# A change to a kernel

A Trainium2 kernel in Tile for eight cores. Each change is traced through the code before it is run; then its result is given, and at the end why.

## The inputs

From the reference program:

~~~python
kernel_name = 'mk_cond_resid_d1_seqx_r2_f433bc'
~~~

The reference program's inputs, by name, type and shape, before any split over the cores:

~~~text
x: bfloat16 [16, 512, 512]
cond_1024: bfloat16 [16, 512]
L0_cond_position: bfloat16 [512, 8, 2]
L0_cond_mod_w: bfloat16 [512, 1536]
L0_cond_mod_b: bfloat16 [1536]
L0_cond_w_qkv: bfloat16 [512, 1536]
L0_cond_w_out: bfloat16 [512, 512]
L0_cond_q_norm_w: bfloat16 [32]
L0_cond_k_norm_w: bfloat16 [32]
~~~

## The kernel

This version passes the check below.

~~~python
import concourse.bass as bass
import concourse.tile as tile
from concourse import mybir
from concourse.masks import make_identity
BF, F16, F32 = mybir.dt.bfloat16, mybir.dt.float16, mybir.dt.float32
ALU = mybir.AluOpType
ACTF = mybir.ActivationFunctionType
AX = mybir.AxisListType
EPS = 1e-6
MS = 1.0
MESH = ("core_a", "core_b", "hbm")
def input_shard_spec():
    return {"x": (MESH, None, None), "cond_1024": (MESH, None)}
def kernel(tc, ins, outs):
    nc = tc.nc
    x, cond = ins["x"], ins["cond_1024"]
    pos, mod_w, mod_b = ins["L0_cond_position"], ins["L0_cond_mod_w"], ins["L0_cond_mod_b"]
    w_qkv, w_out = ins["L0_cond_w_qkv"], ins["L0_cond_w_out"]
    qnw, knw = ins["L0_cond_q_norm_w"], ins["L0_cond_k_norm_w"]
    out = outs[0]
    groups = [list(range(8))]
    import contextlib
    with contextlib.ExitStack() as es:
        const = es.enter_context(tc.sbuf_pool(name="const", bufs=1))
        work = es.enter_context(tc.sbuf_pool(name="work", bufs=2))
        rp = es.enter_context(tc.sbuf_pool(name="rp", bufs=3))
        big = es.enter_context(tc.sbuf_pool(name="big", bufs=2))
        ps_g = es.enter_context(tc.psum_pool(name="ps_g", bufs=2))
        ps_s = es.enter_context(tc.psum_pool(name="ps_s", bufs=2))
        ps_t = es.enter_context(tc.psum_pool(name="ps_t", bufs=2))
        nc.scalar.preload_act_table_set("natural_log_exp_and_others")
        c_sb = const.tile([2, 512], BF, name="c_sb")
        nc.sync.dma_start(out=c_sb[:], in_=cond[:, :])
        wrow = const.tile([1, 64], BF, name="wrow")
        nc.scalar.dma_start(out=wrow[:, 0:32], in_=qnw[:].unsqueeze(0))
        nc.scalar.dma_start(out=wrow[:, 32:64], in_=knw[:].unsqueeze(0))
        x_sb = [const.tile([128, 4, 512], BF, name=f"x_sb{b}") for b in range(2)]
        nc.sync.dma_start(out=x_sb[0][:], in_=x[0].rearrange("(t p) d -> p t d", p=128))
        pos_sb = const.tile([128, 4, 8, 2], BF, name="pos_sb")
        nc.scalar.dma_start(out=pos_sb[:], in_=pos.rearrange("(t p) j c -> p t j c", p=128))
        mb_sb = const.tile([1, 1536], BF, name="mb_sb")
        nc.scalar.dma_start(out=mb_sb[:], in_=mod_b[:].unsqueeze(0))
        wq_v = w_qkv.rearrange("(k p) c -> p k c", p=128)
        mw_v = mod_w.rearrange("(k p) c -> p k c", p=128)
        wq_sb = [const.tile([128, 4, 2, 256], BF, name=f"wq_sb{h}") for h in range(2)]
        mw_ss = const.tile([128, 4, 1024], BF, name="mw_ss")
        mw_g = const.tile([128, 4, 512], BF, name="mw_g")
        wv_sb = const.tile([128, 4, 512], BF, name="wv_sb")
        wo_sb = const.tile([128, 4, 512], BF, name="wo_sb")
        for qk in range(2):
            nc.scalar.dma_start(out=wq_sb[0][:, :, qk, :], in_=wq_v[:, :, qk * 512:qk * 512 + 256])
        nc.sync.dma_start(out=mw_ss[:], in_=mw_v[:, :, 0:1024])
        nc.sync.dma_start(out=wv_sb[:], in_=wq_v[:, :, 1024:1536])
        for qk in range(2):
            nc.scalar.dma_start(out=wq_sb[1][:, :, qk, :], in_=wq_v[:, :, qk * 512 + 256:qk * 512 + 512])
        nc.sync.dma_start(out=x_sb[1][:], in_=x[1].rearrange("(t p) d -> p t d", p=128))
        nc.sync.dma_start(out=mw_g[:], in_=mw_v[:, :, 1024:1536])
        nc.sync.dma_start(out=wo_sb[:], in_=w_out.rearrange("(k p) c -> p k c", p=128))
        ident = const.tile([128, 128], F16, name="ident")
        make_identity(nc, ident[:])
        ones2 = const.tile([1, 128], BF, name="ones2")
        nc.vector.memset(ones2[:], 1.0)
        onesf = const.tile([1, 2], F16, name="onesf")
        nc.vector.memset(onesf[:], 1.0)
        eps_t = const.tile([128, 1], F32, name="eps_t")
        nc.vector.memset(eps_t[:], EPS)
        qkr = [const.tile([128, 2, 2, 64, 8], F16, name=f"qkr{t}") for t in range(4)]
        for t in range(4):
            nc.gpsimd.memset(qkr[t][:, :, :, 32:64, :].rearrange("p h i e m -> p (h i) (e m)"), 0.0)
            nc.gpsimd.memset(qkr[t][:, :, :, 32, 4:8], MS)
        vaug = [const.tile([128, 4, 16, 33], F16, name=f"vaug{b}") for b in range(2)]
        for b in range(2):
            nc.gpsimd.memset(vaug[b][:, :, :, 32:33], 1.0)
        w_ps = ps_g.tile([128, 2, 32], F32, name="g")
        nc.tensor.matmul(w_ps[:], lhsT=ones2[:], rhs=wrow[:].rearrange("o (a e) -> o a e", a=2), start=True, stop=True)
        wt = const.tile([128, 2, 32], F32, name="wt")
        nc.vector.tensor_scalar_mul(wt[:, 0, :], w_ps[:, 0, :], 32 ** -0.5)
        nc.vector.tensor_copy(wt[:, 1, :], w_ps[:, 1, :])
        ss = const.tile([128, 8, 2], F32, name="ss")
        sT = const.tile([128, 4, 2], F16, name="sT")
        def mod_path():
            cT_ps = ps_g.tile([128, 4, 2], F32, name="g")
            for k in range(4):
                nc.tensor.matmul(cT_ps[:, k, :], lhsT=c_sb[:, k * 128:(k + 1) * 128], rhs=ident[0:2, 0:2], start=True, stop=True)
            cT = const.tile([128, 8], F32, name="cT")
            nc.vector.tensor_copy(cT[:], cT_ps[:].rearrange("p k b -> p (k b)"))
            e_c = const.tile([128, 8], F32, name="e_c")
            nc.scalar.activation(out=e_c[:], in_=cT[:], func=ACTF.Exp, scale=-1.0)
            nc.vector.tensor_scalar_add(e_c[:], e_c[:], 1.0)
            nc.vector.reciprocal(e_c[:], e_c[:])
            nc.vector.tensor_mul(sT[:].rearrange("p k b -> p (k b)"), e_c[:], cT[:])
        def mod_ss():
            ss_ps = ps_g.tile([128, 8, 2], F32, name="g")
            for c in range(8):
                for k in range(4):
                    nc.tensor.matmul(ss_ps[:, c, :], lhsT=mw_ss[:, k, c * 128:(c + 1) * 128], rhs=sT[:, k, :], start=(k == 0), stop=False)
                nc.tensor.matmul(ss_ps[:, c, :], lhsT=mb_sb[:, c * 128:(c + 1) * 128], rhs=onesf[:], start=False, stop=True)
            nc.vector.tensor_copy(ss[:, 0:4, :], ss_ps[:, 0:4, :])
            nc.vector.tensor_scalar_add(ss[:, 4:8, :], ss_ps[:, 4:8, :], 1.0)
        CA = const.tile([128, 4, 32, 16], F16, name="CA")
        SB = const.tile([128, 4, 16, 16], F16, name="SB")
        cas = const.tile([128, 4, 2, 32], F32, name="cas")
        sbs = const.tile([128, 4, 2, 16], F32, name="sbs")
        wn = const.tile([128, 2, 8], F32, name="wn")
        def tables():
            nc.vector.tensor_scalar_mul(wn[:], wt[:, :, 1:16:2], -1.0)
            for qk in range(2):
                for r in range(2):
                    cosb = pos_sb[:, :, :, 0]
                    sinb = pos_sb[:, :, :, 1]
                    wb = wt[:, qk, r:16:2].unsqueeze(1).to_broadcast([128, 4, 8])
                    nc.vector.tensor_mul(cas[:, :, qk, r:16:2], cosb, wb)
                    wb2 = (wn[:, qk, :] if r == 0 else wt[:, qk, 0:16:2]).unsqueeze(1).to_broadcast([128, 4, 8])
                    nc.vector.tensor_mul(sbs[:, :, qk, r:16:2], sinb, wb2)
                nc.gpsimd.tensor_copy(cas[:, :, qk, 16:32], wt[:, qk, 16:32].unsqueeze(1).to_broadcast([128, 4, 16]))
            for t in range(4):
                for qk in range(2):
                    nc.gpsimd.tensor_copy(CA[:, t].rearrange("p e (i m) -> p e i m", i=2)[:, :, :, qk * 4:qk * 4 + 4],
                                          cas[:, t, qk, :].unsqueeze(2).unsqueeze(3).to_broadcast([128, 32, 2, 4]))
                    nc.gpsimd.tensor_copy(SB[:, t].rearrange("p e (i m) -> p e i m", i=2)[:, :, :, qk * 4:qk * 4 + 4],
                                          sbs[:, t, qk, :].unsqueeze(2).unsqueeze(3).to_broadcast([128, 16, 2, 4]))
        V, G = nc.vector, nc.gpsimd
        wc = [const.tile([128, 4, 32, 2, 8], F16, name=f"wc{h}") for h in range(2)]
        wm = [const.tile([128, 4, 16], F32, name=f"wm{h}") for h in range(2)]
        def center_mean(h):
            for qk in range(2):
                V.tensor_reduce(out=wm[h][:, :, qk * 8:qk * 8 + 8], in_=wq_sb[h][:, :, qk, :].rearrange("p k (n e) -> p k n e", e=32), op=ALU.add, axis=AX.X)
                yield
            V.tensor_scalar_mul(wm[h][:], wm[h][:], 1.0 / 32)
        def center_sub(h, k, eng):
            eng.tensor_tensor(
                out=wc[h][:, k],
                in0=wq_sb[h][:, k].rearrange("p a c -> p (a c)").rearrange("p (m i e) -> p e i m", i=2, e=32),
                in1=wm[h][:, k, :].rearrange("p (m i) -> p i m", i=2).unsqueeze(1).to_broadcast([128, 32, 2, 8]),
                op=ALU.subtract)
        def center1():
            yield from center_mean(1)
            for k in range(4):
                center_sub(1, k, G)
            yield
        hT = [const.tile([128, 4, 512], F16, name=f"hT{b}") for b in range(2)]
        LNS = {}
        def ln_stats(b):
            mv = work.tile([128, 4, 2], F32, name="mv")
            for t in range(4):
                st = work.tile([128, 6], F32, name="bst")
                V.bn_stats(out=st[:], in_=x_sb[b][:, t, :])
                V.bn_aggr(out=mv[:, t, :], in_=st[:])
                if t % 2:
                    yield
            rs = work.tile([128, 4], F32, name="rs")
            nc.scalar.activation(out=rs[:], in_=mv[:, :, 1], func=ACTF.Ln, bias=eps_t[:])
            nc.scalar.activation(out=rs[:], in_=rs[:], func=ACTF.Exp, scale=-0.5)
            LNS[b] = (mv, rs)
        def ln_xn(b, eng):
            mv, rs = LNS[b]
            xn = work.tile([128, 4, 512], F16, name="xn", bufs=1)
            for t in range(4):
                eng.tensor_scalar(out=xn[:, t, :], in0=x_sb[b][:, t, :], scalar1=mv[:, t, 0:1], scalar2=rs[:, t:t + 1], op0=ALU.subtract, op1=ALU.mult)
            LNS[b] = xn
        def ln_hT(b, act_ks):
            xn = LNS[b]
            for k in range(4):
                tp = ps_g.tile([128, 512], F16, name="g")
                for t in range(4):
                    nc.tensor.transpose(tp[:, t * 128:(t + 1) * 128], xn[:, t, k * 128:(k + 1) * 128], ident[:])
                if k in act_ks:
                    nc.scalar.activation(out=hT[b][:, k, :], in_=tp[:], func=ACTF.Identity, scale=ss[:, 4 + k, b:b + 1], bias=ss[:, k, b:b + 1])
                else:
                    V.tensor_scalar(out=hT[b][:, k, :], in0=tp[:], scalar1=ss[:, 4 + k, b:b + 1], scalar2=ss[:, k, b:b + 1], op0=ALU.mult, op1=ALU.add)
                yield
        def ln1():
            yield from ln_stats(1)
            yield
            ln_xn(1, G)
            yield
        def qk_rope(b, t, h, eng, gap=2):
            ps = ps_g.tile([128, 512], F32, name="g")
            for k in range(4):
                nc.tensor.matmul(ps[:], lhsT=hT[b][:, k, t * 128:(t + 1) * 128], rhs=wc[h][:, k].rearrange("p e a n -> p (e a n)"), start=(k == 0), stop=(k == 3))
            qf = rp.tile([128, 32, 16], F16, name="qf")
            nc.scalar.copy(out=qf[:].rearrange("p e n -> p (e n)"), in_=ps[:])
            sq = rp.tile([128, 32, 16], BF, name="sq")
            nc.scalar.activation(out=sq[:].rearrange("p e n -> p (e n)"), in_=ps[:], func=ACTF.Square)
            t1 = rp.tile([128, 32, 16], F16, name="t1")
            t2 = rp.tile([128, 8, 2, 16], F16, name="t2")
            sbv = SB[:, t].rearrange("p (j r) n -> p j r n", r=2)
            qv = qf[:, 0:16, :].rearrange("p (j r) n -> p j r n", r=2)
            def rot():
                eng.tensor_mul(t1[:], qf[:], CA[:, t])
                for r in range(2):
                    eng.tensor_mul(t2[:, :, r, :], qv[:, :, 1 - r, :], sbv[:, :, r, :])
            def rot2():
                eng.tensor_add(t1[:, 0:16, :], t1[:, 0:16, :], t2[:].rearrange("p j r n -> p (j r) n"))
            for _ in range(gap):
                yield
            rot()
            var = rp.tile([128, 16], F32, name="var")
            V.tensor_reduce(out=var[:], in_=sq[:].rearrange("p e n -> p n e"), op=ALU.add, axis=AX.X)
            rot2()
            for _ in range(gap):
                yield
            rstd = rp.tile([128, 16], F16, name="rstd")
            lnv = rp.tile([128, 16], F32, name="lnv")
            nc.scalar.activation(out=lnv[:], in_=var[:], func=ACTF.Ln, bias=eps_t[:], scale=1.0 / 32)
            nc.scalar.activation(out=rstd[:], in_=lnv[:], func=ACTF.Exp, scale=-0.5)
            yield
            eng.tensor_mul(qkr[t][:, h, :, 0:32, :], t1[:].rearrange("p e (i m) -> p i e m", i=2),
                           rstd[:].rearrange("p (i m) -> p i m", i=2).unsqueeze(2).to_broadcast([128, 2, 32, 8]))
            yield
        QK = {}
        def qk_T(b, h):
            for pp in range(2):
                for qk in range(2):
                    tl = big.tile([128, 2, 512], F16, name=f"T{h}{qk}{pp}")
                    tp = ps_g.tile([128, 2, 512], F16, name="g")
                    for i in range(2):
                        m = qk * 4 + pp * 2 + i
                        for t in range(4):
                            nc.tensor.transpose(
                                tp[:, i, t * 128:(t + 1) * 128],
                                qkr[t][:, h].rearrange("p i e m -> p (i e) m")[:, :, m],
                                ident[:])
                    V.tensor_copy(tl[:], tp[:])
                    for i in range(2):
                        QK[b, qk, h * 4 + pp * 2 + i] = (tl, i)
                    yield
        def v_proj(b):
            for t in range(4):
                ps = ps_g.tile([128, 512], F32, name="g")
                for k in range(4):
                    nc.tensor.matmul(ps[:], lhsT=hT[b][:, k, t * 128:(t + 1) * 128], rhs=wv_sb[:, k, :], start=(k == 0), stop=(k == 3))
                nc.scalar.copy(out=vaug[b][:, t, :, 0:32], in_=ps[:].rearrange("p (h e) -> p h e", e=32))
                yield
        wob = [const.tile([128, 4, 512], F16, name=f"wob{b}") for b in range(2)]
        def gate(b):
            srep = work.tile([128, 4, 128], F16, name="srep", bufs=1)
            G.tensor_copy(srep[:], sT[:, :, b:b + 1].to_broadcast([128, 4, 128]))
            yield
            ps = ps_g.tile([128, 512], F32, name="g")
            for k in range(4):
                nc.tensor.matmul(ps[:], lhsT=srep[:, k, :], rhs=mw_g[:, k, :], start=(k == 0), stop=False)
            nc.tensor.matmul(ps[:], lhsT=ones2[:], rhs=mb_sb[:, 1024:1536], start=False, stop=True)
            g = work.tile([128, 512], F32, name="gate", bufs=1)
            nc.scalar.copy(out=g[:], in_=ps[:])
            for k in range(4):
                G.tensor_mul(wob[b][:, k, :], wo_sb[:, k, :], g[:])
            yield
        osb = [const.tile([128, 4, 512], F16, name=f"osb{b}") for b in range(2)]
        class Unit:
            def __init__(self, b, pr, qts):
                self.b, self.pr, self.qts = b, pr, qts
                self.nq = len(qts)
                self.q0, self.W = qts[0] * 128, len(qts) * 128
                self.g = 512 // self.W
            def S(self, j):
                if j == 0:
                    (self.qT, self.qi), (self.kT, self.ki) = QK[self.b, 0, self.pr], QK[self.b, 1, self.pr]
                    self.nm = rp.tile([128, 2, self.nq], F16, name=f"nm{self.nq}")
                qt = self.qts[j]
                s = ps_s.tile([128, 2, 512], F32, name="s")
                for i in range(2):
                    r = slice(64 * i, 64 * i + 64)
                    nc.tensor.matmul(s[:, i, :], lhsT=self.qT[r, self.qi, qt * 128:(qt + 1) * 128], rhs=self.kT[r, self.ki, :], start=True, stop=True)
                V.tensor_reduce(out=self.nm[:, :, j], in_=s[:], op=ALU.max, axis=AX.X, negate=True)
            def M(self):
                nq = self.nq
                mp = ps_g.tile([2 * nq, 128], F16, name="g")
                nc.tensor.transpose(mp[:], self.nm[:].rearrange("p i j -> p (i j)"), ident[:])
                mr = rp.tile([2 * nq, 128], F16, name=f"mr{nq}")
                nc.scalar.copy(out=mr[:], in_=mp[:])
                for i in range(2):
                    nc.sync.dma_start(out=self.qT[64 * i + 32:64 * i + 33, self.qi, self.q0:self.q0 + self.W].rearrange("o (j p) -> o j p", p=128), in_=mr[i * nq:(i + 1) * nq, :])
            def E(self, n):
                g, W, q0 = self.g, self.W, self.q0
                if n == 0:
                    self.PT = work.tile([128, 4, 2, 512], F16, name="PT")
                k0 = n * g
                for i in range(2):
                    r = slice(64 * i, 64 * i + 64)
                    st = ps_t.tile([128, g, W], F32, name="st")
                    for u in range(g):
                        nc.tensor.matmul(st[:, u, :], lhsT=self.kT[r, self.ki, (k0 + u) * 128:(k0 + u + 1) * 128], rhs=self.qT[r, self.qi, q0:q0 + W], start=True, stop=True)
                    nc.scalar.activation(out=self.PT[:, k0:k0 + g, i, 0:W], in_=st[:], func=ACTF.Exp)
            def PV(self):
                nq = self.nq
                o = ps_g.tile([128, nq, 2, 33], F32, name="g")
                for j in range(nq):
                    for i in range(2):
                        for kt in range(4):
                            nc.tensor.matmul(o[:, j, i, :], lhsT=self.PT[:, kt, i, j * 128:(j + 1) * 128], rhs=vaug[self.b][:, kt, self.pr * 2 + i, :], start=(kt == 0), stop=(kt == 3))
                rr = rp.tile([128, nq, 2], F32, name=f"rr{nq}")
                V.reciprocal(rr[:], o[:, :, :, 32])
                V.tensor_tensor(
                    out=osb[self.b][:, self.qts[0]:self.qts[0] + nq, self.pr * 64:self.pr * 64 + 64].rearrange("p t (i e) -> p t i e", i=2),
                    in0=o[:, :, :, 0:32], in1=rr[:].unsqueeze(3).to_broadcast([128, nq, 2, 32]), op=ALU.mult)
        def finish(b, qts):
            nq = len(qts)
            y = work.tile([128, nq, 512], BF, name=f"y{nq}", bufs=1)
            for j, t in enumerate(qts):
                tp = ps_g.tile([128, 4, 128], F16, name="g")
                for k in range(4):
                    nc.tensor.transpose(tp[:, k, :], osb[b][:, t, k * 128:(k + 1) * 128], ident[:])
                oT = work.tile([128, 4, 128], F16, name="oT")
                V.tensor_copy(oT[:], tp[:])
                yield
                ps = ps_g.tile([128, 512], F32, name="g")
                for k in range(4):
                    nc.tensor.matmul(ps[:], lhsT=oT[:, k, :], rhs=wob[b][:, k, :], start=(k == 0), stop=(k == 3))
                V.tensor_tensor(out=y[:, j, :], in0=ps[:], in1=x_sb[b][:, t, :], op=ALU.add)
                yield
            ev = big.tile([128, 8, nq, 512], BF, name="ev", bufs=1)
            with tc.collective(replica_groups=groups, shared_outs=[ev[:]], sems=1) as cc:
                (recv,) = cc.sems
                inc = cc.remote_dma_broadcast_einops(ev[:], y[:], remote_sem=recv, repeat="R p t f -> S p R t f")
                cc.wait_inc(recv, inc, acquire=[ev[:]])
            q0 = qts[0] * 128
            for j in range(nq):
                nc.sync.dma_start(
                    out=out[:, q0 + j * 128:q0 + (j + 1) * 128, :].rearrange("(r b) p d -> p b r d", b=2)[:, b],
                    in_=ev[:, :, j, :])
        ALL = [0, 1, 2, 3]
        def run(*gens):
            gens = list(gens)
            while gens:
                for g in list(gens):
                    if next(g, "end") == "end":
                        gens.remove(g)
        def chain(*gens):
            for g in gens:
                yield from g
        def stagger(*gens):
            live = []
            gens = list(gens)
            while gens or live:
                if gens:
                    live.append(gens.pop(0))
                for g in list(live):
                    if next(g, "end") == "end":
                        live.remove(g)
                yield
        def every(k, *gens):
            live, gens, n = [], list(gens), 0
            while gens or live:
                if gens and n % k == 0:
                    live.append(gens.pop(0))
                n += 1
                for g in list(live):
                    if next(g, "end") == "end":
                        live.remove(g)
                yield
        def delay(n, gen):
            for _ in range(n):
                yield
            yield from gen
        units = [Unit(0, pr, ALL) for pr in range(8)]
        for qts in ([0, 1], [2], [3]):
            units += [Unit(1, pr, qts) for pr in range(8)]
        fills = {
            0: lambda: chain(every(2, *[qk_rope(0, t, 1, G) for t in range(4)]), qk_T(0, 1)),
            1: lambda: chain(ln1(), delay(2, ln_hT(1, (0, 1, 2, 3)))),
            19: lambda: gate(0),
            12: lambda: chain(every(3, *[qk_rope(1, t, 0, G) for t in range(4)]), qk_T(1, 0)),
            22: lambda: chain(every(2, *[qk_rope(1, t, 1, V if t == 3 else G) for t in range(4)]), qk_T(1, 1)),
            34: lambda: v_proj(1),
            42: lambda: chain(finish(0, [0, 1]), gate(1), finish(0, [2, 3])),
        }
        ET = mybir.EngineType
        with tc.manual_schedule(engines={ET.PE, ET.Activation, ET.DVE}):
            mod_path()
            run(ln_stats(0))
            tables()
            ln_xn(0, V)
            mod_ss()
            run(center_mean(0), ln_hT(0, (1, 3)))
            for k in range(4):
                center_sub(0, k, G if k == 3 else V)
            run(every(1, *[qk_rope(0, t, 0, G if t == 1 else V, gap=1) for t in range(4)]), delay(2, center1()))
            qt0 = qk_T(0, 0)
            next(qt0)
            next(qt0)
            run(delay(1, qt0), v_proj(0))
            idx = 0
            sched = {}
            for u, un in enumerate(units):
                for j in range(un.nq):
                    sched.setdefault(idx, [[], [], [], []])[3].append(lambda un=un, j=j: un.S(j))
                    idx += 1
                last = idx - 1
                nE = 4 // un.g
                sched.setdefault(last + 2, [[], [], [], []])[0].append(lambda un=un: un.M())
                for n in range(nE):
                    sched.setdefault(last + 4 + n * un.nq // nE, [[], [], [], []])[2].append(lambda un=un, n=n: un.E(n))
                pvi = last + 4 + un.nq + 1
                sched.setdefault(pvi, [[], [], [], []])[1].append(lambda un=un, u=u: (un.PV(), done.append(u)))
            done = []
            live = []
            fin = {15: [0, 1], 23: [2], 31: [3]}
            for i in range(max(sched) + 1):
                if i in fills:
                    live.append(fills[i]())
                for grp in [sched.get(i, [[], [], [], []])[q] for q in (0, 3, 1, 2)]:
                    for f in grp:
                        f()
                for u in [u for u in fin if u in done]:
                    live.append(finish(1, fin.pop(u)))
                for g in list(live):
                    if next(g, "end") == "end":
                        live.remove(g)
            run(*live)
~~~

## The check

Each version is built for the chip and then run in the instruction-level simulator with its race detector on. The run must end, and the outputs must be finite and agree with the reference within bounds. A version can fail by a data race, a semaphore race, a deadlock, NaN or inf, wrong values, a read of memory that it has not written, or a refusal by the build. The simulator fills memory that was never written with NaN and refuses most reads of bytes that still belong to an earlier tile. Tile gives a tile its slot at its first write; tiles of one tag take their slots in the order in which the code first writes them, while other ready work may be reordered; a deadlock over slots is found when the kernel is built.

## Change 1, to the kernel above

~~~diff
--- before.py
+++ after.py
@@ -42,7 +42,8 @@
         nc.scalar.dma_start(out=mb_sb[:], in_=mod_b[:].unsqueeze(0))
         wq_v = w_qkv.rearrange("(k p) c -> p k c", p=128)
         mw_v = mod_w.rearrange("(k p) c -> p k c", p=128)
-        wq_sb = [const.tile([128, 4, 2, 256], BF, name=f"wq_sb{h}") for h in range(2)]
+        wq_all = const.tile([128, 2, 4, 2, 256], BF, name="wq_all")
+        wq_sb = [wq_all[:, h] for h in range(2)]
         mw_ss = const.tile([128, 4, 1024], BF, name="mw_ss")
         mw_g = const.tile([128, 4, 512], BF, name="mw_g")
         wv_sb = const.tile([128, 4, 512], BF, name="wv_sb")
@@ -71,11 +72,12 @@
         vaug = [const.tile([128, 4, 16, 33], F16, name=f"vaug{b}") for b in range(2)]
         for b in range(2):
             nc.gpsimd.memset(vaug[b][:, :, :, 32:33], 1.0)
-        w_ps = ps_g.tile([128, 2, 32], F32, name="g")
-        nc.tensor.matmul(w_ps[:], lhsT=ones2[:], rhs=wrow[:].rearrange("o (a e) -> o a e", a=2), start=True, stop=True)
         wt = const.tile([128, 2, 32], F32, name="wt")
-        nc.vector.tensor_scalar_mul(wt[:, 0, :], w_ps[:, 0, :], 32 ** -0.5)
-        nc.vector.tensor_copy(wt[:, 1, :], w_ps[:, 1, :])
+        def w_rep():
+            w_ps = ps_g.tile([128, 2, 32], F32, name="g")
+            nc.tensor.matmul(w_ps[:], lhsT=ones2[:], rhs=wrow[:].rearrange("o (a e) -> o a e", a=2), start=True, stop=True)
+            nc.vector.tensor_scalar_mul(wt[:, 0, :], w_ps[:, 0, :], 32 ** -0.5)
+            nc.vector.tensor_copy(wt[:, 1, :], w_ps[:, 1, :])
         ss = const.tile([128, 8, 2], F32, name="ss")
         sT = const.tile([128, 4, 2], F16, name="sT")
         def mod_path():
@@ -142,12 +144,13 @@
         LNS = {}
         def ln_stats(b):
             mv = work.tile([128, 4, 2], F32, name="mv")
+            st = work.tile([128, 4, 6], F32, name="bst")
             for t in range(4):
-                st = work.tile([128, 6], F32, name="bst")
-                V.bn_stats(out=st[:], in_=x_sb[b][:, t, :])
-                V.bn_aggr(out=mv[:, t, :], in_=st[:])
+                V.bn_stats(out=st[:, t, :], in_=x_sb[b][:, t, :])
                 if t % 2:
                     yield
+            for t in range(4):
+                V.bn_aggr(out=mv[:, t, :], in_=st[:, t, :])
             rs = work.tile([128, 4], F32, name="rs")
             nc.scalar.activation(out=rs[:], in_=mv[:, :, 1], func=ACTF.Ln, bias=eps_t[:])
             nc.scalar.activation(out=rs[:], in_=rs[:], func=ACTF.Exp, scale=-0.5)
@@ -155,7 +158,13 @@
         def ln_xn(b, eng):
             mv, rs = LNS[b]
             xn = work.tile([128, 4, 512], F16, name="xn", bufs=1)
+            if eng is V:
+                nmr = work.tile([128, 4], F32, name="nmr")
+                V.scalar_tensor_tensor(out=nmr[:], in0=mv[:, :, 0], scalar=-1.0, in1=rs[:], op0=ALU.mult, op1=ALU.mult)
             for t in range(4):
+                if eng is V and t in (1, 3):
+                    nc.scalar.activation(out=xn[:, t, :], in_=x_sb[b][:, t, :], func=ACTF.Identity, scale=rs[:, t:t + 1], bias=nmr[:, t:t + 1])
+                    continue
                 eng.tensor_scalar(out=xn[:, t, :], in0=x_sb[b][:, t, :], scalar1=mv[:, t, 0:1], scalar2=rs[:, t:t + 1], op0=ALU.subtract, op1=ALU.mult)
             LNS[b] = xn
         def ln_hT(b, act_ks):
@@ -294,9 +303,15 @@
                 V.tensor_tensor(
                     out=osb[self.b][:, self.qts[0]:self.qts[0] + nq, self.pr * 64:self.pr * 64 + 64].rearrange("p t (i e) -> p t i e", i=2),
                     in0=o[:, :, :, 0:32], in1=rr[:].unsqueeze(3).to_broadcast([128, nq, 2, 32]), op=ALU.mult)
+        spare = [mw_ss[:].rearrange("p k c -> p (k c)").rearrange("p (r t f) -> p r t f", r=8, t=1),
+                 wq_all[:].rearrange("p h k a c -> p (h k a c)").rearrange("p (r t f) -> p r t f", r=8, t=1)]
+        def ev_for(nq):
+            if nq == 1:
+                return spare.pop()
+            return big.tile([128, 8, nq, 512], BF, name="ev", bufs=1)[:]
         def finish(b, qts):
             nq = len(qts)
-            y = work.tile([128, nq, 512], BF, name=f"y{nq}", bufs=1)
+            y = work.tile([128, nq, 512], BF, name=f"y{nq}")
             for j, t in enumerate(qts):
                 tp = ps_g.tile([128, 4, 128], F16, name="g")
                 for k in range(4):
@@ -309,14 +324,14 @@
                     nc.tensor.matmul(ps[:], lhsT=oT[:, k, :], rhs=wob[b][:, k, :], start=(k == 0), stop=(k == 3))
                 V.tensor_tensor(out=y[:, j, :], in0=ps[:], in1=x_sb[b][:, t, :], op=ALU.add)
                 yield
-            ev = big.tile([128, 8, nq, 512], BF, name="ev", bufs=1)
-            with tc.collective(replica_groups=groups, shared_outs=[ev[:]], sems=1) as cc:
+            ev = ev_for(nq)
+            with tc.collective(replica_groups=groups, shared_outs=[ev], sems=1) as cc:
                 (recv,) = cc.sems
-                inc = cc.remote_dma_broadcast_einops(ev[:], y[:], remote_sem=recv, repeat="R p t f -> S p R t f")
-                cc.wait_inc(recv, inc, acquire=[ev[:]])
+                inc = cc.remote_dma_broadcast_einops(ev, y[:], remote_sem=recv, repeat="R p t f -> S p R t f")
+                cc.wait_inc(recv, inc, acquire=[ev])
             q0 = qts[0] * 128
             for j in range(nq):
-                nc.sync.dma_start(
+                nc.gpsimd.dma_start(
                     out=out[:, q0 + j * 128:q0 + (j + 1) * 128, :].rearrange("(r b) p d -> p b r d", b=2)[:, b],
                     in_=ev[:, :, j, :])
         ALL = [0, 1, 2, 3]
@@ -358,9 +373,11 @@
             units += [Unit(1, pr, qts) for pr in range(8)]
         fills = {
             0: lambda: chain(every(2, *[qk_rope(0, t, 1, G) for t in range(4)]), qk_T(0, 1)),
-            1: lambda: chain(ln1(), delay(2, ln_hT(1, (0, 1, 2, 3)))),
+            1: lambda: qt0,
+            2: lambda: v_proj(0),
+            5: lambda: chain(ln1(), delay(2, ln_hT(1, (0, 1, 2, 3)))),
             19: lambda: gate(0),
-            12: lambda: chain(every(3, *[qk_rope(1, t, 0, G) for t in range(4)]), qk_T(1, 0)),
+            13: lambda: chain(every(3, *[qk_rope(1, t, 0, G) for t in range(4)]), qk_T(1, 0)),
             22: lambda: chain(every(2, *[qk_rope(1, t, 1, V if t == 3 else G) for t in range(4)]), qk_T(1, 1)),
             34: lambda: v_proj(1),
             42: lambda: chain(finish(0, [0, 1]), gate(1), finish(0, [2, 3])),
@@ -368,19 +385,21 @@
         ET = mybir.EngineType
         with tc.manual_schedule(engines={ET.PE, ET.Activation, ET.DVE}):
             mod_path()
+            w_rep()
             run(ln_stats(0))
+            mod_ss()
             tables()
             ln_xn(0, V)
-            mod_ss()
-            run(center_mean(0), ln_hT(0, (1, 3)))
+            run(center_mean(0), ln_hT(0, (0, 1, 3)))
             for k in range(4):
                 center_sub(0, k, G if k == 3 else V)
-            run(every(1, *[qk_rope(0, t, 0, G if t == 1 else V, gap=1) for t in range(4)]), delay(2, center1()))
+            run(center1())
+            run(every(1, *[qk_rope(0, t, 0, G if t == 1 else V, gap=1) for t in range(4)]))
             qt0 = qk_T(0, 0)
             next(qt0)
             next(qt0)
-            run(delay(1, qt0), v_proj(0))
             idx = 0
+            LE = lambda un: 4 if un.nq == 4 else 5
             sched = {}
             for u, un in enumerate(units):
                 for j in range(un.nq):
@@ -390,8 +409,8 @@
                 nE = 4 // un.g
                 sched.setdefault(last + 2, [[], [], [], []])[0].append(lambda un=un: un.M())
                 for n in range(nE):
-                    sched.setdefault(last + 4 + n * un.nq // nE, [[], [], [], []])[2].append(lambda un=un, n=n: un.E(n))
-                pvi = last + 4 + un.nq + 1
+                    sched.setdefault(last + LE(un) + n * un.nq // nE, [[], [], [], []])[2].append(lambda un=un, n=n: un.E(n))
+                pvi = last + LE(un) + un.nq + 1
                 sched.setdefault(pvi, [[], [], [], []])[1].append(lambda un=un, u=u: (un.PV(), done.append(u)))
             done = []
             live = []
~~~

### Trace

1. Hunks in order.
- `wq_all` replaces two tiles; `wq_sb[h]` are views.
- The `w_ps` block becomes `w_rep()` (tag "g", writes `wt`).
- `ln_stats`: one `bst` tile [128,4,6], with `bn_aggr` after the loop.
- `ln_xn`: new `nmr`; tiles 1 and 3 go to ScalarE when `eng is V`.
- `spare`/`ev_for`: `mw_ss` and `wq_all` are reused as `ev` when nq is 1; `y` takes bufs 2; output DMAs move to gpsimd.
- `fills`: keys 1 and 2 now hold `qt0` and `v_proj(0)`, `ln1` moves from 1 to 5, and rope (1, h0) moves from 12 to 13.
- Prologue order changes; `LE` shifts E and PV for nq < 4.

2. `wq_all` views. `wq_all[:, h]` has shape [128,4,2,256], as before. The DMAs write `wq_sb[0][:, :, qk, :]` and the h=1 counterpart, four in all, covering every element before `center_mean` and `center_sub` read them. Closed by those DMA lines.

3. Does anything read `wt` before `w_rep`? The readers are in `tables()` (`wt[:, :, 1:16:2]` and the rest). `tables()` is called after `w_rep()`. The matmul operands `ones2` and `wrow` are written earlier by a memset and two DMAs. The two VectorE reads take one PSUM operand each, which is legal.

4. LN statistics. `st[:, t, :]` is written for t=0..3, then `bn_aggr` reads each. With `if t % 2: yield` the yields follow t=1 and t=3; aggregation falls in the third resume. `nmr` is (mean·−1)·rs, and Identity(rs·x + nmr) equals (x − mean)·rs. Scale and bias are [128,1] fp32 pointers, which the Trainium skill's ScalarE page on activation LUTs allows, and `nmr` is written before its use. The values agree.

5. `mod_ss` before `tables`: it reads `sT` from `mod_path`, `mw_ss` from its DMA, and `mb_sb` and `onesf`. `ss` is written before `ln_hT(0)` reads it. Nothing there is missing.

6. Space. Growth is `y2` 2048 B and `y1` 1024 B plus under 300 B of small tiles. Summing: const about 108,000, work about 32,100, rp about 13,800, big 32,768 + 16,384. The total is about 203,000 B, against about 208 KiB = 212,992 B. The slack is over 9 KB, so space holds.

7. Spare buffers. `mw_ss` has 4·1024 = 4096 elements = 8·1·512, and `wq_all` has 2·4·2·256 = 4096. `spare.pop()` gives `wq_all` to the [2] finish and `mw_ss` to the [3] finish; two calls, two entries. The last local reads are in `mod_ss` and `center1`, long before. A peer's write must follow this core's last reads; the tile is declared in `shared_outs=[ev]`, and the builder's ready signal is not printed here. The output DMA on gpsimd reads `ev` after `cc.wait_inc(..., acquire=[ev])`.

8. Now the fills, by hand. A generator is appended at trip i and resumed in the same trip, after the unit work.
- Key 1, `qt0`: two chunks were resumed in the prologue (pp0, both qk). Trip 1 gives pp1 qk0 and trip 2 gives pp1 qk1. Unit 2 (pr 2, pp1) calls `S(0)` at idx 8. In time.
- Key 2, `v_proj(0)`: trips 2..5. Unit 0 has last=3, so PV is at 3+4+4+1 = 12. In time.
- Key 0: ropes start at n=0,2,4,6; each ends on its 7th resume, the last at n=12, so `qk_T(0,1)` runs at trips 13..16. Unit 4 starts at idx 16 and needs pp0, done at 13 and 14. In time.

9. Key 5: is hT[1] complete when the ropes of key 13 read it? Resume by resume:
- i=5: `bn_stats` t=0,1, yield.
- i=6: t=2,3, yield.
- i=7: aggregation, `rs`, return; the bare `yield` of `ln1`.
- i=8: `ln_xn(1, G)`, yield.
- i=9 and i=10: the two yields of `delay(2, ...)`.
- i=11: `ln_hT` k=0. i=12: k=1. i=13: k=2. i=14: k=3.

Key 13 is appended at i=13 behind the key 5 generator in `live`, so k=2 is issued first in that trip. Then `every(3, ...)` at n=0 takes the first rope and resumes it at once. Its opening lines are `for k in range(4): nc.tensor.matmul(ps[:], lhsT=hT[b][:, k, t * 128:(t + 1) * 128], ...)` with b=1, t=0. At k=3 this reads `hT[1][:, 3, 0:128]`, whose only writer, `nc.scalar.activation(out=hT[b][:, k, :], ...)` with k=3, is issued at i=14.

10. Could something rescue that read? In the old code `ln1` started at 1, so k=3 came at i=10 and the ropes at 12: two trips of margin. Now the margin is minus one trip. The matmul precedes the k=3 transposes in the code's PE order, and `manual_schedule(engines={ET.PE, ET.Activation, ET.DVE})` holds that order. A dependency tracked from the code makes the later write wait for the earlier read, not the reverse. `hT` lives in the const pool under its own name, with no memset and no earlier contents, so the bytes of k=3 are unwritten. Its slot exists, because k=0..2 wrote it. Thus the read is not refused as an unplaced tile; it returns the NaN fill.

11. Where the NaN goes: `ps` accumulates k=3 products, so every row of `ps` for t=0 is NaN. `qf` and `sq` copy it, `var` sums it, and `qkr[0]` becomes NaN, then the T tiles, S and the Exp. Rope t=1 starts at n=3, i=16, after k=3, so only t=0 is damaged; its keys still reach every softmax row of heads 0 to 7 (h0) of batch 1.

12. Remaining places. `qk_T(1,0)` runs at i=29..32; unit 8 calls S at 32 and needs pp0, from 29 and 30. Key 22's `qk_T(1,1)` runs at 35..38, and unit 12 starts at 40. Unit 15's PV is 47+5+2+1 = 55, while `gate(1)` is issued by 47. `v_proj(1)` ends at 37, before unit 8's PV at 41. These hold.

13. Weighing. The unwritten `hT[1][:, 3, 0:128]` is read on every schedule, about trip 13, long before any collective. Its cause is a read of unwritten memory, which could be reported as such; but it concerns a partly written tile in its own slot, and what the simulator supplies there is NaN, so non-finite values in the rope projection are the likeliest first report. The forecast is failure by NaN, with an unwritten-read report second.

Verdict before the run: it produces NaN or inf (chance of passing: 3 in 100).

### Result

The version read memory that it had not written, or went out of bounds.

~~~text
concourse.bass_interp.WorkerFailure: Worker process crashed during simulation: 1 (exit code 1), 2 (exit code 1), 3 (exit code 1), 4 (exit code 1), 5 (exit code 1), 6 (exit code 1), 7 (exit code 1), 8 (exit code 1)
Worker 1 raised RuntimeError: Attempt to read data for sbuf tensor hT1_182 (id: 40) accessed memory that's uninitialized
(The other workers' errors are in this exception's `raised`, and on stderr.)
~~~

## Trying a fix

Step 9 found this fault: `hT1_182` in the message is `hT[1]`, whose k=3 quarter the key 13 rope reads in trip 13, before its write in trip 14. Starting the `ln1` chain at key 4 moves that write to trip 13, ahead of the rope in `live`.

~~~diff
--- before.py
+++ after.py
@@ -376,5 +376,5 @@
             1: lambda: qt0,
             2: lambda: v_proj(0),
-            5: lambda: chain(ln1(), delay(2, ln_hT(1, (0, 1, 2, 3)))),
+            4: lambda: chain(ln1(), delay(2, ln_hT(1, (0, 1, 2, 3)))),
             19: lambda: gate(0),
             13: lambda: chain(every(3, *[qk_rope(1, t, 0, G) for t in range(4)]), qk_T(1, 0)),
~~~

The chain started at 4 writes k=0 to k=3 in trips 10 to 13, and it stands before key 13 in `live`, so all four writes precede the first rope. No tile or byte is added, and the other fill keys stay. The remaining risk is a fault hidden until now: the reused `mw_ss` and `wq_all` as broadcast targets, or slot waits around unit 17, whose order resembles that of the passing kernel. A pass is likely. Chance of passing: 86 in 100.

The patched version passed the check.

The run confirms that the read of `hT[1]` is cured and that no further fault shows in this check; the patched version was not run on a chip. The patch cures the fault. It gives up one trip of the later start that the change gave `ln1`, and leaves no whole trip between the k=3 write and the rope, only their order in `live`. Starting the key 13 ropes at 14 instead would also put the k=3 write first (not run).

## Why change 1 failed

Tile tracks dependencies in the order in which the code issues the accesses, so a later write waits for the earlier read and never the reverse. A matmul loop over all k therefore needs the last k issued before it. In the passing kernel, key 1 put k=3 at trip 10 and the ropes began at 12. A chip would be harmed by the failing order: the matmul consumes bytes that this program has not yet written (not run).

The trace in hindsight. The cause was right, but the manner of failure was wrong: NaN was ranked first, while the simulator refused the read. Step 9 decided it; its trips 11 to 14 against 13 recount correctly.

The end of step 10 is false: "it returns the NaN fill". The slot does exist, as that step says, but the message shows the read itself raising "uninitialized". Step 13 repeats it in "failure by NaN, with an unwritten-read report second"; the order is the reverse, and the verdict of NaN or inf falls with it.

Step 11 describes a spread that never ran. Step 7 left the peers' ready signal open as unprinted; the patched version keeps those lines, so that doubt is settled only for the check, not for a chip.

To carry over. When start trips of interleaved generators are moved, count the trip of the last write that a consumer reads against that consumer's trip, including the order within one trip. A read of an unwritten part of a placed tile can be refused at the read itself, as it was here.
